# A change to a kernel

A Trainium2 kernel in Tile for eight cores. Each change is traced through the code before it is run; then its result is given, and at the end why.

## The inputs

From the reference program:

~~~python
kernel_name = 'mk_decoder_preln_d1_seqx_r4_f9f6ab'
~~~

The reference program's inputs, by name, type and shape, before any split over the cores:

~~~text
x: bfloat16 [8, 256, 256]
ctx_1024: bfloat16 [8, 256, 256]
L0_attn_Wq: bfloat16 [256, 256]
L0_attn_bq: bfloat16 [256]
L0_attn_Wk: bfloat16 [256, 256]
L0_attn_bk: bfloat16 [256]
L0_attn_Wv: bfloat16 [256, 256]
L0_attn_bv: bfloat16 [256]
L0_attn_Wo: bfloat16 [256, 256]
L0_attn_bo: bfloat16 [256]
L0_xattn_Wq: bfloat16 [256, 256]
L0_xattn_Wk: bfloat16 [256, 256]
L0_xattn_Wv: bfloat16 [256, 256]
L0_xattn_Wfc: bfloat16 [256, 256]
L0_ffn_gamma: bfloat16 [256]
L0_ffn_beta: bfloat16 [256]
L0_ffn_Wg: bfloat16 [8, 256]
L0_ffn_W1: bfloat16 [8, 256, 1024]
L0_ffn_b1: bfloat16 [8, 1024]
L0_ffn_W2: bfloat16 [8, 1024, 256]
L0_ffn_b2: bfloat16 [8, 256]
~~~

## The kernel

This version passes the check below.

~~~python
import numpy as np
import ml_dtypes
from concourse import bass, mybir
from concourse.libnrt import TRN2_NUM_CORES_PER_NODE as NODE
from concourse.libnrt import PhysicalAddress, get_dma_mask_from_physical, logical_to_physical_core_id
from concourse.kernels.custom_comms.operand import DstId, remote_transfer
F32 = mybir.dt.float32
BF = mybir.dt.bfloat16
I32 = mybir.dt.int32
U32 = mybir.dt.uint32
AF = mybir.ActivationFunctionType
OP = mybir.AluOpType
AX = mybir.AxisListType
ET = mybir.EngineType
P = 128
EPS = 1e-5
W = 256
def input_shard_spec():
    ax = ("core_a", "core_b", "hbm")
    return {"x": (ax, None, None), "ctx_1024": (ax, None, None)}
def kernel(tc, ins, outs):
    nc = tc.nc
    with (
        tc.sbuf_pool(name="sb", bufs=1) as sb,
        tc.sbuf_pool(name="rot", bufs=4) as rot,
        tc.psum_pool(name="ps", bufs=6) as ps,
    ):
        body(tc, nc, ins, outs[0], sb, rot, ps)
def body(tc, nc, ins, out, sb, rot, ps):
    V, S, G, T, SY = nc.vector, nc.scalar, nc.gpsimd, nc.tensor, nc.sync
    g = lambda n: ins["L0_" + n]
    cb_ = np.zeros((P, 392), np.float32)
    cb_[:, 0:128] = np.eye(128)
    cb_[:, 128:256] = np.kron(np.eye(8), np.ones((16, 16)))
    cb_[:, 256:264] = np.kron(np.eye(8), np.ones((16, 1)))
    cb_[:, 264:392] = np.triu(np.ones((128, 128)), 1)
    cdram = nc.inline_tensor(cb_.astype(ml_dtypes.bfloat16), name="consts_bf")
    iodram = nc.inline_tensor(np.tile(np.arange(1, W + 1), (P, 1)).astype(ml_dtypes.bfloat16), name="consts_io")
    def bank(dt=F32, shape=None):
        return ps.tile(shape or [P, 512], dt, name="bank", tag="bank")
    def ld(eng, name, shape, src, dt=BF):
        t = sb.tile(shape, dt, name=name)
        eng.dma_start(out=t[:], in_=src)
        return t
    nat = lambda ap: ap.rearrange("(t p) d -> p t d", p=P)
    row = lambda ap: ap.rearrange("(o d) -> o d", o=1)
    S.preload_act_table_set("natural_log_exp_and_others")
    pid = nc.partition_id()
    with tc.manual_schedule():
        def ldT(name, src):
            t = sb.tile([P, 2, 256], BF, name=name)
            SY.dma_start_transpose(out=t[:], in_=src)
            return t
        xs = ld(SY, "xs", [P, 2, 256], nat(ins["x"][0, :, :]))
        cst = ld(S, "cst", [P, 392], cdram[:, :])
        ident, ltri = cst[:, 0:128], cst[:, 264:392]
        wk_n = ld(SY, "wk_n", [P, 2, 256], nat(g("attn_Wk")[:, :]))
        wv_n = ld(SY, "wv_n", [P, 2, 256], nat(g("attn_Wv")[:, :]))
        wq_n = ld(SY, "wq_n", [P, 2, 256], nat(g("attn_Wq")[:, :]))
        cx = ld(SY, "cx", [P, 2, 256], nat(ins["ctx_1024"][0, :, :]))
        wkv = sb.tile([P, 2, 2, 256], BF, name="wkv")
        SY.dma_start(out=wkv[:, :, 0, :], in_=nat(g("xattn_Wk")[:, :]))
        SY.dma_start(out=wkv[:, :, 1, :], in_=nat(g("xattn_Wv")[:, :]))
        wo_n = ld(SY, "wo_n", [P, 2, 256], nat(g("attn_Wo")[:, :]))
        woT = ldT("woT", g("attn_Wo")[:, :])
        qm = sb.tile([P, 2, 2, 256], BF, name="qm")
        SY.dma_start(out=qm[:, :, 0, :], in_=nat(g("xattn_Wq")[:, :]))
        wfc = sb.tile([P, 2, 272], BF, name="wfc")
        SY.dma_start(out=wfc[:, :, 0:256], in_=nat(g("xattn_Wfc")[:, :]))
        wxT = ldT("wxT", g("xattn_Wq")[:, :])
        wfT = ldT("wfT", g("xattn_Wfc")[:, :])
        iota = ld(SY, "iota", [P, W], iodram[:, :])
        ones = sb.tile([P, 512], BF, name="ones")
        V.memset(ones[:], 1.0)
        brow = sb.tile([P, 4, 256], BF, name="brow")
        V.memset(brow[:], 0.0)
        vin = sb.tile([P, 256], BF, name="vin")
        V.memset(vin[:], 0.0)
        b2n = sb.tile([P, 256], BF, name="b2n")
        V.memset(b2n[:], 0.0)
        b1t = sb.tile([P, 8, P], BF, name="b1t")
        V.memset(b1t[:], 0.0)
        def brow_ld(i, n):
            G.dma_start(out=brow[0:1, i, :], in_=row(g(n)[:]))
        brow_ld(0, "attn_bk")
        brow_ld(2, "attn_bv")
        brow_ld(1, "attn_bq")
        w1 = [sb.tile([P, 2, 1024], BF, name=f"w1_{e}") for e in range(8)]
        w2 = [sb.tile([P, 8, 256], BF, name=f"w2_{e}") for e in range(8)]
        b7 = sb.tile([P, 256], BF, name="b7")
        for e in range(8):
            if e == 5:
                SY.dma_start(out=b7[:], in_=g("ffn_b2")[7:8, :].to_broadcast([P, 256]))
            SY.dma_start(out=w1[e][:], in_=g("ffn_W1")[e, :, :].rearrange("(k p) f -> p k f", p=P))
            SY.dma_start(out=w2[e][:], in_=g("ffn_W2")[e, :, :].rearrange("(k p) d -> p k d", p=P))
        onef = sb.tile([P, P], F32, name="onef")
        V.memset(onef[:], 1.0)
        ye = [sb.tile([P, 2, W], BF, name=f"ye{i}") for i in range(2)]
        yT = sb.tile([P, 2, 512 + W], BF, name="yT")
        hh = [sb.tile([P, 8, W], BF, name=f"hh{i}") for i in range(2)]
        y7 = sb.tile([P, 2, 256], BF, name="y7")
        every = sb.tile([P, 8, 512], BF, name="every")
        fsel = sb.tile([P, 8, W], BF, name="fsel")
        def warm(n):
            pw = bank()
            for _ in range(n):
                T.matmul(pw[:], ones[:, 0:P], ones[:], start=True, stop=True)
        def T2(name, w=256, dt=BF):
            return sb.tile([P, 2, w], dt, name=name)
        mhalf = sb.tile([P, 2], F32, name="mhalf")
        G.memset(mhalf[:], -0.5)
        def cb(name, val):
            t = sb.tile([P, 1], F32, name=name)
            V.memset(t[:], float(val))
            return t[:]
        LN16 = float(0.5 * np.log(65536.0))
        c_eps, c_eps10, c_den = cb("c_eps", EPS), cb("c_eps10", 1e-10 / 1.00001), cb("c_den", 1e-6)
        def rsq(dst, src, bias, tag):
            l = rot.tile(list(src.shape), F32, name="l", tag="rsq" + tag)
            S.activation(l[:], src, AF.Ln, bias=bias)
            S.activation(dst, l[:], AF.Exp, scale=-0.5)
        def transp(src):
            pt = bank(BF, [P, 2, 256])
            for t in range(2):
                for k in range(2):
                    T.transpose(pt[:, k, t * P:(t + 1) * P], src[:, t, k * P:(k + 1) * P], ident)
            return pt
        warm(6)
        mv = sb.tile([P, 2, 2], F32, name="mv")
        rstd = sb.tile([P, 2], F32, name="rstd")
        h, xc = T2("h"), T2("xc")
        hT = sb.tile([P, 2, 2, P], BF, name="hT")
        wkT = T2("wkT")
        sts = []
        for t in range(2):
            st = rot.tile([P, 6], F32, name="st")
            V.bn_stats(st[:], xs[:, t, :])
            sts.append(st)
        for t in range(2):
            V.bn_aggr(mv[:, t, :], sts[t][:])
        rsq(rstd[:], mv[:, :, 1], c_eps, "a")
        brow_ld(3, "attn_bo")
        G.dma_start(out=vin[0:8, :], in_=g("ffn_Wg")[:, :])
        G.dma_start(out=vin[8:9, :], in_=row(g("ffn_gamma")[:]))
        G.dma_start(out=vin[9:10, :], in_=row(g("ffn_beta")[:]))
        G.dma_start(out=b2n[0:8, :], in_=g("ffn_b2")[:, :])
        G.dma_start(out=b1t[0:8, :, :], in_=g("ffn_b1")[:, :].rearrange("e (k f) -> k e f", f=P))
        G.memset(yT[:], 0.0)
        G.memset(y7[:], 0.0)
        for t in range(2):
            V.tensor_scalar(xc[:, t, :], xs[:, t, :], mv[:, t, 0:1], None, OP.subtract)
        wqT, wvT, cT = T2("wqT"), T2("wvT"), T2("cT")
        pt = transp(wk_n)
        S.copy(wkT[:], pt[:])
        ptv = transp(wv_n)
        for t in range(2):
            V.tensor_scalar(h[:, t, :], xc[:, t, :], rstd[:, t:t + 1], None, OP.mult)
        for t in range(2):
            ph_ = bank(BF, [P, 2, P])
            for k in range(2):
                T.transpose(ph_[:, k, :], h[:, t, k * P:(k + 1) * P], ident)
            (V.tensor_copy if t == 0 else S.copy)(hT[:, t, :, :], ph_[:])
        S.copy(wvT[:], ptv[:])
        pt = transp(wq_n)
        V.tensor_copy(wqT[:], pt[:])
        small = ps.tile([P, 256], F32, name="small", tag="small", bufs=1)
        o1 = ones[:, 0:P]
        kr, ke, vs, qr, qe = T2("kr"), T2("ke"), T2("vs"), T2("qr"), T2("qe")
        m_ = sb.tile([P, 256], F32, name="phi_m")
        r_ = sb.tile([P, 256], F32, name="phi_r")
        rq = T2("phi_q", dt=F32)
        pk = []
        for t in range(2):
            pk.append(bank())
            for k in range(2):
                T.matmul(pk[t][:, 0:256], hT[:, t, k, :], wkT[:, k, :], start=(k == 0), stop=False)
            T.matmul(pk[t][:, 0:256], o1, brow[:, 0, :], start=False, stop=True)
        ptc = transp(cx)
        pv = [bank(F32, [P, 256]) for _ in range(2)]
        for t in range(2):
            for k in range(2):
                T.matmul(pv[t][:], hT[:, t, k, :], wvT[:, k, :], start=(k == 0), stop=False)
            T.matmul(pv[t][:], o1, brow[:, 2, :], start=False, stop=True)
        for k in range(2):
            for c in range(2):
                T.matmul(small[:, k:k + 1], wo_n[:, c, k * P:(k + 1) * P], ones[:, 0:1], start=(c == 0), stop=(c == 1))
        pq = [bank(F32, [P, 256]) for _ in range(2)]
        for m in range(2):
            for k in range(2):
                T.matmul(pq[m][:], wqT[:, k, m * P:(m + 1) * P], hT[:, :, k, :], start=(k == 0), stop=False)
            T.matmul(pq[m][:], brow[:, 1, m * P:(m + 1) * P], ones[:, 0:256], start=False, stop=True)
        for k in range(2):
            T.matmul(small[:, 16 + k * 10:26 + k * 10], vin[:, k * P:(k + 1) * P], ident[:, 0:10], start=True, stop=True)
            T.matmul(small[:, 36 + k:37 + k], brow[:, 3, k * P:(k + 1) * P], ident[:, 0:1], start=True, stop=True)
        wom = sb.tile([P, 2], F32, name="wom")
        boc, bocc = sb.tile([P, 2], F32, name="boc"), sb.tile([P, 2], F32, name="bocc")
        cols = sb.tile([P, 2, 10], F32, name="cols")
        V.tensor_scalar(m_[:], pk[0][:, 0:256], 0.0, None, OP.min)
        S.activation(r_[:], pk[1][:, 0:256], AF.Relu, scale=-1.0)
        V.tensor_scalar(kr[:, 0, :], pk[0][:, 0:256], 0.0, None, OP.max)
        S.activation(ke[:, 0, :], m_[:], AF.Exp)
        S.activation(ke[:, 1, :], r_[:], AF.Exp, scale=-1.0)
        V.tensor_scalar(kr[:, 1, :], pk[1][:, 0:256], 0.0, None, OP.max)
        V.tensor_copy(vs[:, 0, :], pv[0][:])
        S.copy(vs[:, 1, :], pv[1][:])
        V.tensor_copy(cT[:], ptc[:])
        for m in range(2):
            S.activation(rq[:, m, :], pq[m][:], AF.Relu, scale=-1.0)
        for m in range(2):
            S.activation(qe[:, m, :], rq[:, m, :], AF.Exp, scale=-1.0)
        V.tensor_scalar(wom[:], small[:, 0:2], 1.0 / 256, None, OP.mult)
        V.tensor_copy(boc[:], small[:, 36:38])
        bob = sb.tile([P, 2], BF, name="bob")
        V.tensor_copy(bob[:], boc[:])
        V.tensor_scalar(qr[:, 0, :], pq[0][:], 0.0, None, OP.max)
        S.activation(qr[:, 1, :], pq[1][:], AF.Relu)
        V.tensor_copy(cols[:], small[:, 16:36].rearrange("p (k e) -> p k e", k=2))
        gam = sb.tile([P, 2], F32, name="gam")
        gb = sb.tile([P, 2, 17], F32, name="gb")
        G.memset(gb[:, :, 8:9], 1.0 / 256)
        G.tensor_scalar(gam[:], cols[:, :, 8], float(1.00001 ** -0.5), None, OP.mult)
        bet = cols[:, :, 9]
        for k in range(2):
            G.tensor_scalar(gb[:, k, 0:8], cols[:, k, 0:8], gam[:, k:k + 1], None, OP.mult)
            G.tensor_scalar(gb[:, k, 9:17], cols[:, k, 0:8], cols[:, k, 9:10], None, OP.mult)
        wocT = T2("wocT")
        G.tensor_scalar(wocT[:, 0, :], woT[:, 0, :], wom[:, 0:1], None, OP.subtract)
        kvm = sb.tile([P, 2, 2, P], BF, name="kvm")
        pz = bank(F32, [P, 512])
        kparts = [(x, t) for t in range(2) for x in (kr, ke)]
        for m in range(2):
            mm = slice(m * P, (m + 1) * P)
            for i, (x, t) in enumerate(kparts):
                T.matmul(pz[:, 256 + m:257 + m], x[:, t, mm], ones[:, 0:1], start=(i == 0), stop=(i == 3))
            for i, (x, t) in enumerate(kparts):
                T.matmul(pz[:, mm], x[:, t, mm], vs[:, t, mm], start=(i == 0), stop=(i == 3))
        pc = [bank() for _ in range(2)]
        for t in range(2):
            for k in range(2):
                T.matmul(pc[t][:], cT[:, k, t * P:(t + 1) * P], wkv[:, k, :, :].rearrange("p a b -> p (a b)"), start=(k == 0), stop=(k == 1))
        mask = cst[:, 128:256]
        zs = sb.tile([P, 2], F32, name="zs")
        V.tensor_copy(zs[:], pz[:, 256:258])
        for m in range(2):
            V.tensor_tensor(kvm[:, m, 0, :], pz[:, m * P:(m + 1) * P], mask, OP.mult)
            V.tensor_scalar(kvm[:, m, 1, :], mask, zs[:, m:m + 1], None, OP.mult)
        nk = sb.tile([P, 2], F32, name="nk")
        nkm = sb.tile([P, 2], F32, name="nkm")
        rk = sb.tile([P, 2], BF, name="rk")
        for t in range(2):
            junk = rot.tile([P, 256], F32, name="junk")
            S.activation(junk[:], pc[t][:, 0:256], AF.Square, accum_out=nk[:, t:t + 1])
        vvs = []
        for t in range(2):
            vv = rot.tile([P, 256], F32, name="vv")
            V.tensor_copy(vv[:], pc[t][:, 256:512])
            vvs.append(vv)
        V.tensor_scalar(nkm[:], nk[:], 1e-24, None, OP.max)
        G.tensor_tensor(rk[:], nkm[:], mhalf[:], OP.pow)
        G.tensor_scalar(wocT[:, 1, :], woT[:, 1, :], wom[:, 1:2], None, OP.subtract)
        pns = []
        for m in range(2):
            pn = bank(F32, [P, 2, 256])
            for j in (1, 0):
                for x in (qe, qr):
                    T.matmul(pn[:, j, :], kvm[:, m, j, :], x[:, m, :], start=(x is qe), stop=(x is qr))
            pns.append(pn)
        oT = T2("oT")
        den, rd = T2("den", dt=F32), T2("rd", dt=F32)
        for m in range(2):
            S.activation(den[:, m, :], pns[m][:, 1, :], AF.Ln, bias=c_den)
        for m in range(2):
            S.activation(rd[:, m, :], den[:, m, :], AF.Exp, scale=-1.0)
        prod = T2("prod")
        gT = sb.tile([P, 2, 2, 17], BF, name="gT")
        V.tensor_copy(gT[:, 0, :, :], gb[:])
        V.tensor_tensor(prod[:, 0, :], pc[0][:, 0:256], vvs[0][:], OP.mult)
        V.tensor_tensor(prod[:, 1, :], pc[1][:, 0:256], vvs[1][:], OP.mult)
        V.tensor_tensor(gT[:, 1, :, :], gb[:], gT[:, 0, :, :], OP.subtract)
        G.tensor_copy(fsel[:], ident[:, 0:8].unsqueeze(2).to_broadcast([P, 8, W]))
        G.memset(hh[1][:], 0.0)
        for y in ye:
            G.memset(y[:], 0.0)
        pa = ps.tile([P, 2, 256], F32, name="pa", tag="acc", bufs=1)
        for t in range(2):
            T.matmul(pa[:, t, :], ident, xs[:, t, :], start=(t == 0), stop=False, skip_group_check=True)
            T.matmul(pa[:, t, :], ident, cx[:, t, :], start=False, stop=False, skip_group_check=True)
            T.matmul(pa[:, t, :], o1, brow[:, 3, :], start=False, stop=False, skip_group_check=True)
        xT, xsq = T2("x1cT"), T2("xsq")
        pxs = []
        for c in range(2):
            px = bank()
            for t in range(2):
                T.matmul(px[:, t * P:(t + 1) * P], xc[:, t, c * P:(c + 1) * P], ident, start=(t == 0), stop=False, skip_group_check=True)
            pxs.append(px)
        for k in range(2):
            T.matmul(small[:, 40:41], o1, bob[:, k:k + 1], start=(k == 0), stop=(k == 1))
        for j in range(2):
            for k in range(2):
                T.matmul(small[:, 48:65], o1, gT[:, j, k, :], start=(j + k == 0), stop=(j + k == 2))
        for k in range(2):
            T.matmul(small[:, 208 + k * 8:216 + k * 8], b2n[:, k * P:(k + 1) * P], ident[:, 0:8], start=True, stop=True)
        V.scalar_tensor_tensor(bocc[:], small[:, 40:41].to_broadcast([P, 2]), -1.0 / 256, boc[:], OP.mult, OP.add)
        gsb = sb.tile([P, 8], F32, name="gsb")
        cbias = sb.tile([P, 8], F32, name="cbias")
        for m in range(2):
            for t in range(2):
                T.matmul(small[:, 96 + m:97 + m], prod[:, t, m * P:(m + 1) * P], rk[:, t:t + 1], start=(t == 0), stop=(t == 1))
        for m in range(2):
            for j in range(2):
                for k in range(2):
                    T.matmul(small[:, 66 + m * 9:75 + m * 9], wfT[:, k, m * P:(m + 1) * P], gT[:, j, k, 0:9], start=(j + k == 0), stop=(j + k == 2))
        V.tensor_tensor(oT[:, 0, :], pns[0][:, 0, :], rd[:, 0, :], OP.mult)
        V.tensor_tensor(oT[:, 1, :], pns[1][:, 0, :], rd[:, 1, :], OP.mult)
        for m in range(2):
            for c in range(2):
                T.matmul(pxs[c][:, 0:256], wocT[:, m, c * P:(c + 1) * P], oT[:, m, :], start=False, stop=(m == 1), skip_group_check=True)
        kvc = sb.tile([P, 2], F32, name="kvc")
        for t in range(2):
            for m in range(2):
                T.matmul(pa[:, t, :], oT[:, m, t * P:(t + 1) * P], woT[:, m, :], start=False, stop=(m == 1), skip_group_check=True)
        V.tensor_copy(kvc[:], small[:, 96:98])
        V.tensor_scalar(xT[:, 0, :], pxs[0][:, 0:256], bocc[:, 0:1], None, OP.add)
        S.activation(xT[:, 1, :], pxs[1][:, 0:256], AF.Identity, bias=bocc[:, 1:2])
        V.tensor_copy(wfc[:, :, 256:265], small[:, 66:84].rearrange("p (m e) -> p m e", m=2))
        wxqT = T2("wxqT")
        for m in range(2):
            V.tensor_scalar(wxqT[:, m, :], wxT[:, m, :], kvc[:, m:m + 1], None, OP.mult)
        for c in range(2):
            V.tensor_tensor(xsq[:, c, :], xT[:, c, :], xT[:, c, :], OP.mult)
        x2 = T2("x2", dt=F32)
        y1 = T2("y1", dt=F32)
        z = T2("z")
        mv2 = sb.tile([P, 2, 2], F32, name="mv2")
        nq = sb.tile([P, 2], F32, name="nq")
        rn = sb.tile([P, 2], F32, name="rn")
        s2 = sb.tile([P, 2], F32, name="s2")
        s3 = sb.tile([P, 2], F32, name="s3")
        lg = T2("lg", 8, F32)
        r0 = T2("r0", 9, F32)
        poq = [bank(F32, [P, 256]) for _ in range(2)]
        for t in range(2):
            for c in range(2):
                T.matmul(poq[t][:], xT[:, c, t * P:(t + 1) * P], qm[:, c, 0, :], start=(c == 0), stop=(c == 1))
        S.copy(y1[:], pa[:])
        for t in range(2):
            junk = rot.tile([P, 256], F32, name="junk")
            S.activation(junk[:], poq[t][:], AF.Square, accum_out=nq[:, t:t + 1])
        pms = []
        for c in range(2):
            pm_ = bank()
            for m in range(2):
                T.matmul(pm_[:, 0:256], wxqT[:, m, c * P:(c + 1) * P], wfc[:, m, 0:256], start=(m == 0), stop=(m == 1))
            pms.append(pm_)
        for u in range(2):
            for c in range(2):
                T.matmul(small[:, 104 + u:105 + u], xsq[:, c, u * P:(u + 1) * P], ones[:, 0:1], start=(c == 0), stop=(c == 1))
        mg = sb.tile([P, 2, 9], BF, name="mg")
        pmg = small[:, 224:242].rearrange("p (c e) -> p c e", c=2)
        for c in range(2):
            for m in range(2):
                T.matmul(pmg[:, c, :], wxqT[:, m, c * P:(c + 1) * P], wfc[:, m, 256:265], start=(m == 0), stop=(m == 1))
        ve1 = sb.tile([P, 2], F32, name="ve1")
        iv1 = sb.tile([P, 2], F32, name="iv1")
        lb1 = sb.tile([P, 2], F32, name="lb1")
        V.tensor_copy(qm[:, 0, 1, :], pms[0][:, 0:256])
        V.tensor_scalar(ve1[:], small[:, 104:106], 1.0 / 256, EPS, OP.mult, OP.add)
        V.tensor_copy(mg[:], pmg)
        V.reciprocal(iv1[:], ve1[:])
        S.copy(qm[:, 1, 1, :], pms[1][:, 0:256])
        pom = bank(F32, [P, 2, 256])
        for t in range(2):
            for c in range(2):
                T.matmul(pom[:, t, :], xT[:, c, t * P:(t + 1) * P], qm[:, c, 1, :], start=(c == 0), stop=(c == 1))
        S.activation(lb1[:], ve1[:], AF.Ln)
        for t in range(2):
            V.tensor_scalar(nq[:, t:t + 1], nq[:, t:t + 1], iv1[:, t:t + 1], 1e-24, OP.mult, OP.max)
        V.tensor_scalar(lb1[:], lb1[:], -0.5, LN16, OP.mult, OP.add)
        for t in range(2):
            S.activation(rn[:, t:t + 1], nq[:, t:t + 1], AF.Ln, scale=65536.0)
        for t in range(2):
            S.activation(rn[:, t:t + 1], rn[:, t:t + 1], AF.Exp, scale=-0.5, bias=lb1[:, t:t + 1])
        V.tensor_scalar(gsb[:], small[:, 48:56], -1.0, None, OP.mult)
        V.tensor_copy(cbias[:], small[:, 57:65])
        pr = small[:, 112:148].rearrange("p (t e) -> p t e", t=2)
        for t in range(2):
            tt = slice(t * P, (t + 1) * P)
            for j in range(2):
                for k in range(2):
                    T.matmul(pr[:, t, 0:9], cT[:, k, tt], gT[:, j, k, 0:9], start=(j + k == 0), stop=False)
            for j in range(2):
                for k in range(2):
                    T.matmul(pr[:, t, 0:9], xT[:, k, tt], gT[:, j, k, 0:9], start=False, stop=(j + k == 2))
            for k in range(2):
                T.matmul(pr[:, t, 9:18], xT[:, k, tt], mg[:, k, :], start=(k == 0), stop=(k == 1))
        warm(13)
        sts = [rot.tile([P, 6], F32, name="st") for _ in range(2)]
        for t in range(2):
            V.scalar_tensor_tensor(x2[:, t, :], pom[:, t, :], rn[:, t:t + 1], y1[:, t, :], OP.mult, OP.add)
        for t in range(2):
            V.bn_stats(sts[t][:], x2[:, t, :])
        V.tensor_copy(r0[:], pr[:, :, 0:9])
        for t in range(2):
            V.bn_aggr(mv2[:, t, :], sts[t][:])
        rsq(s2[:], mv2[:, :, 1], c_eps10, "b")
        for t in range(2):
            V.scalar_tensor_tensor(r0[:, t, :], pr[:, t, 9:18], rn[:, t:t + 1], r0[:, t, :], OP.mult, OP.add)
        for t in range(2):
            V.scalar_tensor_tensor(r0[:, t, 0:8], gsb[:], r0[:, t, 8:9], r0[:, t, 0:8], OP.mult, OP.add)
        nms = sb.tile([P, 2], F32, name="nms")
        V.scalar_tensor_tensor(nms[:], mv2[:, :, 0], -1.0, s2[:], OP.mult, OP.mult)
        S.activation(z[:, 0, :], x2[:, 0, :], AF.Identity, scale=s2[:, 0:1], bias=nms[:, 0:1])
        S.preload_act_table_set("gelu_apprx_tanh_and_others")
        G.tensor_scalar(z[:, 1, :], x2[:, 1, :], s2[:, 1:2], nms[:, 1:2], OP.mult, OP.add)
        a3 = sb.tile([P, 2], F32, name="a3")
        c3 = sb.tile([P, 2], F32, name="c3")
        G.tensor_scalar(a3[:], mv2[:, :, 1], EPS, None, OP.add)
        G.tensor_tensor(s3[:], a3[:], mhalf[:], OP.pow)
        G.tensor_scalar(a3[:], s3[:], 1.0, None, OP.add)
        G.tensor_tensor(c3[:], s3[:], mv2[:, :, 0], OP.mult)
        G.tensor_scalar(c3[:], c3[:], -1.0, None, OP.mult)
        mx = T2("mx", 8, F32)
        ix = T2("ix", 8, U32)
        io8 = sb.tile([P, 8], F32, name="io8")
        V.tensor_scalar(io8[:], iota[:, 0:8], -1.0, None, OP.add)
        for t in range(2):
            V.scalar_tensor_tensor(lg[:, t, :], r0[:, t, 0:8], s2[:, t:t + 1], cbias[:], OP.mult, OP.add)
        for t in range(2):
            V.max(mx[:, t, :], lg[:, t, :])
        for t in range(2):
            V.max_index(ix[:, t, :], mx[:, t, :], lg[:, t, :])
        io8b = io8[:].unsqueeze(1).to_broadcast([P, 2, 8])
        oh = sb.tile([P, 2, 2, 8], F32, name="oh")
        for j in range(2):
            V.tensor_tensor(oh[:, j, :, :], io8b, ix[:, :, j:j + 1].to_broadcast([P, 2, 8]), OP.is_equal)
        cs = T2("cs", 24)
        sel = cs[:, :, 16:24]
        V.tensor_tensor(sel, oh[:, 0, :, :], oh[:, 1, :, :], OP.add)
        pp = small[:, 160:208]
        T.matmul(pp[:, 0:8], ltri, sel[:, 0, :], start=True, stop=True)
        T.matmul(pp[:, 8:16], ltri, sel[:, 1, :], start=True, stop=False)
        T.matmul(pp[:, 8:16], ones[:, 0:P], sel[:, 0, :], start=False, stop=True)
        for t in range(2):
            T.matmul(pp[:, 16:24], ones[:, 0:P], sel[:, t, :], start=(t == 0), stop=(t == 1))
        pos = T2("pos", 8, F32)
        ci = sb.tile([1, 8], I32, name="ci")
        ci2 = sb.tile([1, 8], I32, name="ci2")
        V.tensor_scalar(ci[0:1, 0:8], pp[0:1, 16:24], 1.0, None, OP.max)
        V.scalar_tensor_tensor(pos[:], pp[:, 0:16].rearrange("p (t e) -> p t e", t=2), 1.0, sel, OP.add, OP.mult)
        warm(3)
        WHY = "sums of 0/1 selections of this core's 256 tokens"
        engs = {"pe": (T, ET.PE), "act": (S, ET.Activation), "dve": (V, ET.DVE)}
        r1, r2, rB = {}, {}, {}
        def load_counts(key):
            eng, et = engs[key]
            k1, kw, k2 = eng.to_reg(1), eng.to_reg(W), eng.to_reg(2)
            _, cnt = nc.values_load_multi_w_load_instructions(ci[0:1, :], engines=[et], min_val=1, max_val=256, skip_runtime_bounds_check_because=WHY)
            for e in range(8):
                r1[key, e], r2[key, e] = eng.shape_register(e), eng.shape_register(8 + e)
            u = [(k1, k1)] * 3
            def move(*es):
                eng.move_shape(
                    [r[key, e] for e in es for r in (r1, r2)],
                    [s for e in es for s in ([(k1, cnt[e])] + u, [(k1, cnt[e]), (kw, k2)] + u[:2])],
                )
            def rest():
                for e in (1, 3, 5):
                    move(e, e + 1)
                move(7)
                if key != "act":
                    rB[key] = eng.shape_register(16)
                    eng.move_shape([rB[key]], [[(k1, (cnt[7] + 127) // 128 * 255 - 254)] + u])
            move(0)
            return rest
        def d1(ap, key, e):
            return ap.shape_from_register(r1[key, e])
        def d2(ap, key, e):
            return ap.shape_from_register(r2[key, e])
        acc = [None, None]
        def onehot(e, eng):
            pm_ = rot.tile([P, 2, W], BF, name="pm", bufs=6)
            for t in range(2):
                eng.tensor_scalar(pm_[:, t, :], iota[:], pos[:, t, e:e + 1], None, OP.is_equal)
            return pm_
        def gather_mm(e, pm_):
            px = [bank(F32, [P, W]) for _ in range(2)]
            for k in range(2):
                for t in range(2):
                    T.matmul(d1(px[k][:], "pe", e), z[:, t, k * P:(k + 1) * P], d1(pm_[:, t, :], "pe", e), start=(t == 0), stop=(t == 1))
            return px
        def gather_ev(e, px):
            xg = rot.tile([P, 2, W], BF, name="xg", bufs=2)
            V.tensor_scalar(d1(xg[:, 0, :], "dve", e), d1(px[0][:], "dve", e), gam[:, 0:1], bet[:, 0:1], OP.mult, OP.add)
            S.activation(d1(xg[:, 1, :], "act", e), d1(px[1][:], "act", e), AF.Identity, scale=gam[:, 1:2], bias=bet[:, 1:2])
            return xg
        def l1(e, xg, b):
            ph = bank(F32, [P, 2, W])
            T.matmul(d2(ph[:], "pe", e), b1t[:, e, :], d2(fsel[:, 2 * b:2 * b + 2, :], "pe", e), start=True, stop=False, skip_group_check=True)
            for j in range(2):
                f = 2 * b + j
                for k in range(2):
                    T.matmul(d1(ph[:, j, :], "pe", e), w1[e][:, k, f * P:(f + 1) * P], d1(xg[:, k, :], "pe", e), start=False, stop=(k == 1), skip_group_check=True)
            S.activation(d2(hh[e % 2][:, 2 * b:2 * b + 2, :], "act", e), d2(ph[:], "act", e), AF.Gelu_apprx_tanh)
        def l2(e, py, d):
            for f in range(8):
                T.matmul(d1(py[:, d, :], "pe", e), w2[e][:, f, d * P:(d + 1) * P], d1(hh[e % 2][:, f, :], "pe", e), start=(f == 0), stop=(f == 7))
        def y_ev(e, py, d):
            S.activation(d1(ye[e % 2][:, d, :], "act", e), d1(py[:, d, :], "act", e), AF.Identity, bias=b2c[:, d, e:e + 1])
        def place(e):
            V.tensor_copy(yT[:, :, bass.ds(off[e], W)], ye[e % 2][:])
        ys = sb.tile([P, 4, 256], BF, name="ys")
        GT = sb.tile([P, 6, 2, P], BF, name="GT")
        ex = T2("ex", 8, F32)
        ssum = sb.tile([P, 2], F32, name="ssum")
        dn = sb.tile([P, 2], F32, name="dn")
        gt = sb.tile([P, 2, 2], F32, name="gt")
        g7 = sb.tile([P, 2], F32, name="g7")
        posc = sb.tile([P, 2, 2, 2], F32, name="posc")
        pw = [T2(f"pw{i}", W) for i in range(3)]
        res = T2("res", dt=F32)
        b2c = T2("b2c", 8, F32)
        def prefix():
            V.tensor_tensor_scan(cs[:, 0, 1:9], ones[:, 0:8], cs[:, 0, 16:24], 0.0, OP.mult, OP.add)
            V.tensor_tensor_scan(cs[:, 1, 1:9], ones[:, 0:8], cs[:, 1, 16:24], 0.0, OP.mult, OP.add)
        th = T2("th", 8, F32)
        def softmax_a():
            V.tensor_tensor(th[:], mx[:], mx[:, :, 0:1].to_broadcast([P, 2, 8]), OP.subtract)
        def softmax_b():
            V.tensor_scalar(ex[:], th[:], -1.0, 1.0, OP.mult, OP.add)
            V.reciprocal(ex[:], ex[:])
            V.scalar_tensor_tensor(ex[:], th[:], 1.0, ex[:], OP.add, OP.mult)
            V.tensor_reduce(ssum[:], ex[:], AX.X, OP.add)
        def gates_a():
            offs = sb.tile([P, 8], F32, name="offs")
            pq2 = T2("pq2", 8, F32)
            pr2 = sb.tile([P, 2, 2, 7], F32, name="pr2")
            V.scalar_tensor_tensor(dn[:], ssum[:], 1e-9, ex[:, :, 1], OP.mult, OP.add)
            V.tensor_copy(offs[:], pp[:, 24:32])
            V.tensor_scalar(dn[:], dn[:], 1.0, None, OP.add)
            V.tensor_tensor(pq2[:], pos[:], offs[:].unsqueeze(1).to_broadcast([P, 2, 8]), OP.add)
            V.reciprocal(gt[:, 0, :], dn[:])
            for j in range(2):
                V.tensor_tensor(pr2[:, j, :, :], pq2[:, :, 0:7], oh[:, j, :, 0:7], OP.mult)
            V.tensor_tensor(gt[:, 1, :], gt[:, 0, :], ex[:, :, 1], OP.mult)
            V.tensor_reduce(posc[:, 0, :, :], pr2[:], AX.X, OP.add)
            V.tensor_scalar(posc[:, 1, :, :], posc[:, 0, :, :], -256.0, None, OP.add)
        def gates_b():
            g8 = sb.tile([P, 2], F32, name="g8")
            V.tensor_tensor(g7[:], oh[:, 0, :, 7], gt[:, 0, :], OP.mult)
            V.tensor_tensor(g8[:], oh[:, 1, :, 7], gt[:, 1, :], OP.mult)
            V.tensor_tensor(g7[:], g7[:], g8[:], OP.add)
        def scat(i, t):
            if True:
                tmp = rot.tile([P, 2, W], BF, name="ptmp", bufs=4)
                for j in range(2):
                    V.tensor_scalar(tmp[:, j, :], iota[:], posc[:, i, j, t:t + 1], gt[:, j, t:t + 1], OP.is_equal, OP.mult)
                G.tensor_tensor(pw[i][:, t, :], tmp[:, 0, :], tmp[:, 1, :], OP.add)
        def scat_last():
            for t in range(2):
                V.tensor_scalar(pw[2][:, t, :], iota[:], pos[:, t, 7:8], g7[:, t:t + 1], OP.is_equal, OP.mult)
        def scat_t(i):
            pt = bank(BF, [P, 2, 2, P])
            for j in range(2):
                for t in range(2):
                    T.transpose(pt[:, j, t, :], pw[i][:, t, j * P:(j + 1) * P], ident)
            S.copy(GT[:, 2 * i:2 * i + 2, :, :], pt[:])
        def back(i):
            pt = bank(BF, [P, 2, 256])
            for j in range(2):
                for d in range(2):
                    T.transpose(pt[:, j, d * P:(d + 1) * P], yT[:, d, (2 * i + j) * P:(2 * i + j + 1) * P], ident)
            V.tensor_copy(ys[:, 2 * i:2 * i + 2, :], pt[:])
        def accum(t, j, src, start=False, stop=False):
            T.matmul(acc[t][:], GT[:, j, t, :], src, start=start, stop=stop, skip_group_check=True)
        V.memset(cs[:, :, 0:1], 0.0)
        pm = [None] * 8
        pm[0] = onehot(0, V)
        rest = load_counts("pe")
        px = gather_mm(0, pm[0])
        warm(1)
        rest()
        rest = load_counts("dve")
        rest_a = load_counts("act")
        xg = gather_ev(0, px)
        rest()
        rest_a()
        pm[1] = onehot(1, V)
        for e in range(4, 8):
            pm[e] = onehot(e, G)
        G.memset(every[:, 0, 0:16], 0.0)
        for e in range(8):
            l1(e, xg, 0)
            l1(e, xg, 1)
            if e < 7:
                px = gather_mm(e + 1, pm[e + 1])
                xgn = gather_ev(e + 1, px)
            if e == 0:
                V.tensor_copy(b2c[:], small[:, 208:224].rearrange("p (k e) -> p k e", k=2))
                prefix()
                softmax_a()
                pm[2] = onehot(2, V)
            if e == 2:
                gates_a()
            if e in (3, 5):
                for t in range(2):
                    scat(e // 2 - 1, t)
            if e == 3:
                for t in range(2):
                    G.tensor_scalar(res[:, t, :], x2[:, t, :], a3[:, t:t + 1], c3[:, t:t + 1], OP.mult, OP.add)
            if e == 4:
                gates_b()
                scat_last()
            if e > 0:
                py = bank(F32, [P, 2, W])
                l2(e - 1, py, 0)
            if e < 7:
                l1(e, xg, 2)
            if e == 1:
                for t in range(2):
                    T.matmul(pp[:, 24:32], ones[:, 0:P], cs[:, t, 0:8], start=(t == 0), stop=(t == 1))
                V.tensor_copy(ci2[0:1, :], pp[0:1, 24:32])
                _, off = nc.values_load_multi_w_load_instructions(ci2[0:1, :], engines=[ET.DVE], min_val=0, max_val=512, skip_runtime_bounds_check_because=WHY)
                pm[3] = onehot(3, V)
            if e > 0:
                l2(e - 1, py, 1)
                for d in range(2):
                    y_ev(e - 1, py, d)
                place(e - 1)
            if e == 7:
                l1(e, xg, 2)
            l1(e, xg, 3)
            if e == 0:
                S.activation(th[:], th[:], AF.Tanh, scale=0.5)
            if e == 1:
                softmax_b()
            if e == 5:
                scat_t(0)
            if e == 6:
                scat_t(2)
            if e == 7:
                scat_t(1)
            xg = xgn
        pd = [bank(F32, [P, P]) for _ in range(2)]
        def l2_last(fs):
            for f in fs:
                for d in range(2):
                    T.matmul(pd[d][:], hh[1][:, f, 0:P], w2[7][:, f, d * P:(d + 1) * P], start=(f == 0), stop=(f == 7))
        dB = lambda ap, key: ap.shape_from_register(rB[key])
        l2_last(range(4))
        back(0)
        back(1)
        l2_last((4, 5))
        pe_ = bank(F32, [P, 256])
        T.matmul(dB(pe_[:], "pe"), fsel[:, 7, 0:P], dB(b2n[:], "pe"), start=True, stop=False)
        for f in range(8):
            T.matmul(dB(pe_[:], "pe"), hh[1][:, f, P:2 * P], dB(w2[7][:, f, :], "pe"), start=False, stop=(f == 7))
        l2_last((6, 7))
        for t in range(2):
            acc[t] = ps.tile([P, 256], F32, name="acc", tag=("acc", "small")[t], bufs=1)
        V.tensor_copy(dB(y7[:, 1, :], "dve"), dB(pe_[:], "dve"))
        for d in range(2):
            V.tensor_tensor(y7[:, 0, d * P:(d + 1) * P], pd[d][:], b7[:, d * P:(d + 1) * P], OP.add)
        fin = T2("fin")
        for t in range(2):
            for j in range(4):
                accum(t, j, ys[:, j, :], start=(j == 0))
            T.matmul(dB(acc[t][:], "pe"), GT[:, 5, t, :], dB(y7[:, 1, :], "pe"), start=False, stop=False, skip_group_check=True)
            accum(t, 4, y7[:, 0, :], stop=True)
            V.tensor_tensor(fin[:, t, :], acc[t][:], res[:, t, :], OP.add)
    with tc.collective(replica_groups=[list(range(8))], shared_outs=[every[:]], sems=7) as cc:
        send_to_rank0(tc, cc, every, fin)
    store = lambda eng, b, src: eng.dma_start(out=out[b, :, :].rearrange("(t p) d -> p t d", p=P), in_=src)
    with tc.If(pid == 0):
        store(SY, 0, fin[:])
        for b in (1, 2, 4, 6, 7, 3, 5):
            store(SY if b in (1, 6, 3) else S, b, every[:, b, :].rearrange("p (t d) -> p t d", t=2))
def send_to_rank0(tc, cc, every, fin):
    phys = lambda lg, slot: logical_to_physical_core_id(lg, slot, trn_type="TRN2")
    alike = all(phys(k, 0) == phys(k, 1) for k in range(NODE))
    for arm in tc.SwitchCoreId([ET.Pool], n=NODE if alike else 4 * NODE):
        slot = 0 if alike else arm.node_id_4 & 1
        lg = arm.logical % NODE
        rank = lg % 8
        first = lg - rank
        mask = lambda r: get_dma_mask_from_physical(phys(first + r, slot), phys(first, slot))
        if rank == 0:
            cc.wait_entry_barrier(synchronizes=[every[:]])
            for r in range(1, 8):
                cc.wait_inc(cc.sems[r - 1], bin(mask(r)).count("1"), acquire=[every[:, r, :]])
        else:
            to = PhysicalAddress.from_phys(phys(first, slot))
            cc.remote_dma_fused([
                remote_transfer(
                    dst_ids=[DstId(rid=to.rid, pnc=to.pnc)],
                    dma_engine_mask=mask(rank),
                    remote_sem=cc.sems[rank - 1].sem,
                    src=fin[:].rearrange("p t d -> p (t d)"),
                    dst=every[:, rank, :],
                )
            ])
~~~

## The check

Each version is built for the chip and then run in the instruction-level simulator with its race detector on. The run must end, and the outputs must be finite and agree with the reference within bounds. A version can fail by a data race, a semaphore race, a deadlock, NaN or inf, wrong values, a read of memory that it has not written, or a refusal by the build. The simulator fills memory that was never written with NaN and refuses most reads of bytes that still belong to an earlier tile. Tile gives a tile its slot at its first write; tiles of one tag take their slots in the order in which the code first writes them, while other ready work may be reordered; a deadlock over slots is found when the kernel is built.

## Change 1, to the kernel above

~~~diff
--- before.py
+++ after.py
@@ -67,9 +67,6 @@
         SY.dma_start(out=qm[:, :, 0, :], in_=nat(g("xattn_Wq")[:, :]))
         wfc = sb.tile([P, 2, 272], BF, name="wfc")
         SY.dma_start(out=wfc[:, :, 0:256], in_=nat(g("xattn_Wfc")[:, :]))
-        wxT = ldT("wxT", g("xattn_Wq")[:, :])
-        wfT = ldT("wfT", g("xattn_Wfc")[:, :])
-        iota = ld(SY, "iota", [P, W], iodram[:, :])
         ones = sb.tile([P, 512], BF, name="ones")
         V.memset(ones[:], 1.0)
         brow = sb.tile([P, 4, 256], BF, name="brow")
@@ -87,18 +84,18 @@
         brow_ld(1, "attn_bq")
         w1 = [sb.tile([P, 2, 1024], BF, name=f"w1_{e}") for e in range(8)]
         w2 = [sb.tile([P, 8, 256], BF, name=f"w2_{e}") for e in range(8)]
-        b7 = sb.tile([P, 256], BF, name="b7")
         for e in range(8):
-            if e == 5:
-                SY.dma_start(out=b7[:], in_=g("ffn_b2")[7:8, :].to_broadcast([P, 256]))
             SY.dma_start(out=w1[e][:], in_=g("ffn_W1")[e, :, :].rearrange("(k p) f -> p k f", p=P))
+            if e == 0:
+                wxT = ldT("wxT", g("xattn_Wq")[:, :])
+                wfT = ldT("wfT", g("xattn_Wfc")[:, :])
+                iota = ld(SY, "iota", [P, W], iodram[:, :])
             SY.dma_start(out=w2[e][:], in_=g("ffn_W2")[e, :, :].rearrange("(k p) d -> p k d", p=P))
         onef = sb.tile([P, P], F32, name="onef")
         V.memset(onef[:], 1.0)
         ye = [sb.tile([P, 2, W], BF, name=f"ye{i}") for i in range(2)]
         yT = sb.tile([P, 2, 512 + W], BF, name="yT")
         hh = [sb.tile([P, 8, W], BF, name=f"hh{i}") for i in range(2)]
-        y7 = sb.tile([P, 2, 256], BF, name="y7")
         every = sb.tile([P, 8, 512], BF, name="every")
         fsel = sb.tile([P, 8, W], BF, name="fsel")
         def warm(n):
@@ -145,8 +142,6 @@
         G.dma_start(out=vin[9:10, :], in_=row(g("ffn_beta")[:]))
         G.dma_start(out=b2n[0:8, :], in_=g("ffn_b2")[:, :])
         G.dma_start(out=b1t[0:8, :, :], in_=g("ffn_b1")[:, :].rearrange("e (k f) -> k e f", f=P))
-        G.memset(yT[:], 0.0)
-        G.memset(y7[:], 0.0)
         for t in range(2):
             V.tensor_scalar(xc[:, t, :], xs[:, t, :], mv[:, t, 0:1], None, OP.subtract)
         wqT, wvT, cT = T2("wqT"), T2("wvT"), T2("cT")
@@ -278,7 +273,6 @@
         V.tensor_tensor(prod[:, 1, :], pc[1][:, 0:256], vvs[1][:], OP.mult)
         V.tensor_tensor(gT[:, 1, :, :], gb[:], gT[:, 0, :, :], OP.subtract)
         G.tensor_copy(fsel[:], ident[:, 0:8].unsqueeze(2).to_broadcast([P, 8, W]))
-        G.memset(hh[1][:], 0.0)
         for y in ye:
             G.memset(y[:], 0.0)
         pa = ps.tile([P, 2, 256], F32, name="pa", tag="acc", bufs=1)
@@ -450,7 +444,7 @@
         warm(3)
         WHY = "sums of 0/1 selections of this core's 256 tokens"
         engs = {"pe": (T, ET.PE), "act": (S, ET.Activation), "dve": (V, ET.DVE)}
-        r1, r2, rB = {}, {}, {}
+        r1, r2 = {}, {}
         def load_counts(key):
             eng, et = engs[key]
             k1, kw, k2 = eng.to_reg(1), eng.to_reg(W), eng.to_reg(2)
@@ -467,9 +461,6 @@
                 for e in (1, 3, 5):
                     move(e, e + 1)
                 move(7)
-                if key != "act":
-                    rB[key] = eng.shape_register(16)
-                    eng.move_shape([rB[key]], [[(k1, (cnt[7] + 127) // 128 * 255 - 254)] + u])
             move(0)
             return rest
         def d1(ap, key, e):
@@ -509,14 +500,13 @@
         def place(e):
             V.tensor_copy(yT[:, :, bass.ds(off[e], W)], ye[e % 2][:])
         ys = sb.tile([P, 4, 256], BF, name="ys")
-        GT = sb.tile([P, 6, 2, P], BF, name="GT")
+        GT = sb.tile([P, 4, 2, P], BF, name="GT")
         ex = T2("ex", 8, F32)
         ssum = sb.tile([P, 2], F32, name="ssum")
         dn = sb.tile([P, 2], F32, name="dn")
         gt = sb.tile([P, 2, 2], F32, name="gt")
-        g7 = sb.tile([P, 2], F32, name="g7")
         posc = sb.tile([P, 2, 2, 2], F32, name="posc")
-        pw = [T2(f"pw{i}", W) for i in range(3)]
+        pw = [T2(f"pw{i}", W) for i in range(2)]
         res = T2("res", dt=F32)
         b2c = T2("b2c", 8, F32)
         def prefix():
@@ -533,43 +523,29 @@
         def gates_a():
             offs = sb.tile([P, 8], F32, name="offs")
             pq2 = T2("pq2", 8, F32)
-            pr2 = sb.tile([P, 2, 2, 7], F32, name="pr2")
+            pr2 = sb.tile([P, 2, 2, 8], F32, name="pr2")
             V.scalar_tensor_tensor(dn[:], ssum[:], 1e-9, ex[:, :, 1], OP.mult, OP.add)
             V.tensor_copy(offs[:], pp[:, 24:32])
             V.tensor_scalar(dn[:], dn[:], 1.0, None, OP.add)
             V.tensor_tensor(pq2[:], pos[:], offs[:].unsqueeze(1).to_broadcast([P, 2, 8]), OP.add)
             V.reciprocal(gt[:, 0, :], dn[:])
             for j in range(2):
-                V.tensor_tensor(pr2[:, j, :, :], pq2[:, :, 0:7], oh[:, j, :, 0:7], OP.mult)
+                V.tensor_tensor(pr2[:, j, :, :], pq2[:], oh[:, j, :, :], OP.mult)
             V.tensor_tensor(gt[:, 1, :], gt[:, 0, :], ex[:, :, 1], OP.mult)
             V.tensor_reduce(posc[:, 0, :, :], pr2[:], AX.X, OP.add)
             V.tensor_scalar(posc[:, 1, :, :], posc[:, 0, :, :], -256.0, None, OP.add)
-        def gates_b():
-            g8 = sb.tile([P, 2], F32, name="g8")
-            V.tensor_tensor(g7[:], oh[:, 0, :, 7], gt[:, 0, :], OP.mult)
-            V.tensor_tensor(g8[:], oh[:, 1, :, 7], gt[:, 1, :], OP.mult)
-            V.tensor_tensor(g7[:], g7[:], g8[:], OP.add)
         def scat(i, t):
             if True:
                 tmp = rot.tile([P, 2, W], BF, name="ptmp", bufs=4)
                 for j in range(2):
                     V.tensor_scalar(tmp[:, j, :], iota[:], posc[:, i, j, t:t + 1], gt[:, j, t:t + 1], OP.is_equal, OP.mult)
                 G.tensor_tensor(pw[i][:, t, :], tmp[:, 0, :], tmp[:, 1, :], OP.add)
-        def scat_last():
-            for t in range(2):
-                V.tensor_scalar(pw[2][:, t, :], iota[:], pos[:, t, 7:8], g7[:, t:t + 1], OP.is_equal, OP.mult)
         def scat_t(i):
             pt = bank(BF, [P, 2, 2, P])
             for j in range(2):
                 for t in range(2):
                     T.transpose(pt[:, j, t, :], pw[i][:, t, j * P:(j + 1) * P], ident)
             S.copy(GT[:, 2 * i:2 * i + 2, :, :], pt[:])
-        def back(i):
-            pt = bank(BF, [P, 2, 256])
-            for j in range(2):
-                for d in range(2):
-                    T.transpose(pt[:, j, d * P:(d + 1) * P], yT[:, d, (2 * i + j) * P:(2 * i + j + 1) * P], ident)
-            V.tensor_copy(ys[:, 2 * i:2 * i + 2, :], pt[:])
         def accum(t, j, src, start=False, stop=False):
             T.matmul(acc[t][:], GT[:, j, t, :], src, start=start, stop=stop, skip_group_check=True)
         V.memset(cs[:, :, 0:1], 0.0)
@@ -607,9 +583,6 @@
             if e == 3:
                 for t in range(2):
                     G.tensor_scalar(res[:, t, :], x2[:, t, :], a3[:, t:t + 1], c3[:, t:t + 1], OP.mult, OP.add)
-            if e == 4:
-                gates_b()
-                scat_last()
             if e > 0:
                 py = bank(F32, [P, 2, W])
                 l2(e - 1, py, 0)
@@ -636,36 +609,35 @@
             if e == 5:
                 scat_t(0)
             if e == 6:
-                scat_t(2)
-            if e == 7:
                 scat_t(1)
             xg = xgn
-        pd = [bank(F32, [P, P]) for _ in range(2)]
-        def l2_last(fs):
-            for f in fs:
-                for d in range(2):
-                    T.matmul(pd[d][:], hh[1][:, f, 0:P], w2[7][:, f, d * P:(d + 1) * P], start=(f == 0), stop=(f == 7))
-        dB = lambda ap, key: ap.shape_from_register(rB[key])
-        l2_last(range(4))
-        back(0)
-        back(1)
-        l2_last((4, 5))
-        pe_ = bank(F32, [P, 256])
-        T.matmul(dB(pe_[:], "pe"), fsel[:, 7, 0:P], dB(b2n[:], "pe"), start=True, stop=False)
-        for f in range(8):
-            T.matmul(dB(pe_[:], "pe"), hh[1][:, f, P:2 * P], dB(w2[7][:, f, :], "pe"), start=False, stop=(f == 7))
-        l2_last((6, 7))
         for t in range(2):
             acc[t] = ps.tile([P, 256], F32, name="acc", tag=("acc", "small")[t], bufs=1)
-        V.tensor_copy(dB(y7[:, 1, :], "dve"), dB(pe_[:], "dve"))
+        fin = T2("fin")
+        def back(pt, j, d):
+            T.transpose(pt[:, d * P:(d + 1) * P], yT[:, d, j * P:(j + 1) * P], ident)
+        pb = bank(BF, [P, 2, 256])
+        for j in range(2):
+            for d in range(2):
+                back(pb[:, j, :], j, d)
+        V.tensor_copy(ys[:, 0:2, :], pb[:])
+        py7 = [bank(F32, [P, W]) for _ in range(2)]
         for d in range(2):
-            V.tensor_tensor(y7[:, 0, d * P:(d + 1) * P], pd[d][:], b7[:, d * P:(d + 1) * P], OP.add)
-        fin = T2("fin")
-        for t in range(2):
-            for j in range(4):
+            for f in range(8):
+                T.matmul(d1(py7[d][:], "pe", 7), w2[7][:, f, d * P:(d + 1) * P], d1(hh[1][:, f, :], "pe", 7), start=(f == 0), stop=(f == 7))
+            V.tensor_scalar(yT[:, d, bass.ds(off[7], W)], py7[d][:], b2c[:, d, 7:8], None, OP.add)
+        for t in range(2):
+            for j in range(2):
                 accum(t, j, ys[:, j, :], start=(j == 0))
-            T.matmul(dB(acc[t][:], "pe"), GT[:, 5, t, :], dB(y7[:, 1, :], "pe"), start=False, stop=False, skip_group_check=True)
-            accum(t, 4, y7[:, 0, :], stop=True)
+        pbs = [bank(BF, [P, 256]) for _ in range(2)]
+        for d in range(2):
+            for j in range(2):
+                back(pbs[j], 2 + j, d)
+        S.copy(ys[:, 2, :], pbs[0][:])
+        V.tensor_copy(ys[:, 3, :], pbs[1][:])
+        for t in range(2):
+            for j in (2, 3):
+                accum(t, j, ys[:, j, :], stop=(j == 3))
             V.tensor_tensor(fin[:, t, :], acc[t][:], res[:, t, :], OP.add)
     with tc.collective(replica_groups=[list(range(8))], shared_outs=[every[:]], sems=7) as cc:
         send_to_rank0(tc, cc, every, fin)
~~~

### Trace

1. Diff in order.
 - `wxT`, `wfT`, `iota`: same SY queue, issued after `w1[0]` instead of before the expert weights.
 - `b7`, `y7` and its memset removed; memsets of `yT` and `hh[1]` removed.
 - `rB` and shape register 16 removed.
 - `GT` goes from 6 blocks to 4, `pw` from 3 tiles to 2.
 - `pr2` widens from 7 to 8 experts; `gates_b`, `scat_last`, `scat_t(2)` removed; `scat_t(1)` moves from e=7 to e=6.
 - Tail: `pd`/`pe_` replaced by `pb`, `py7` (two banks), `pbs` (two banks), all of tag "bank"; expert 7 now goes into `yT` at `off[7]` directly from PSUM; `accum` runs over j 0..3.

2. Moved loads. `wxT` is first read by `wxqT`, `wfT` by the matmuls into `small[:, 66+...]`, `iota` by `io8` and `onehot`. All come later in the code under the same names, so Tile orders each read after its DMA. The transposes stay on SY with `woT`, and no second transposing queue appears. Only timing moves.

3. `hh[1]` without its memset: is any column read that was not written? Writes are `d2(hh[e % 2][:, 2*b:2*b+2, :], "act", e)`, `cnt[e]` columns in each of two rows, for b=0..3. Reads in `l2` are `d1(hh[e % 2][:, f, :], "pe", e)`, `cnt[e]` columns. The new expert 7 loop reads `d1(hh[1][:, f, :], "pe", 7)`, again `cnt[7]`. The old reads of `hh[1][:, f, 0:P]` are gone, so the memset has no remaining reader.

4. `yT` without its memset. `place(e)` writes 256 columns at `off[e]` for e=0..6, and `off[e+1]-off[e]` is at most 256, so there is no gap. `place(0)` writes 0..255. The eight counts sum to 512 (256 tokens, two selections each), so `off[7] = 512 - cnt[7]`, at least 256. The new write covers `off[7]` to `off[7]+255`, with an end of at most 768, the size of the tile. Transposes read columns 0..511, all written by then. `pb` reads 0..255 before expert 7 lands, and since `off[7] >= 256` those columns are final.

5. `ye` keeps its memset, and `place` reads all 256 columns although `y_ev` writes `cnt[e]`; the rest are zeros or an earlier expert's values, overwritten in `yT` by the next expert or past 512.

6. Gates. `pq2[:]` is [P,2,8] and `oh[:, j, :, :]` is [P,2,8], matching `pr2[:, j]`. The reduction gives [P,2,2]. Positions are 1-based, up to 512; `posc[1]` subtracts 256, and `iota` runs over 1..256, which bf16 holds exactly. `pw[0]` is filled at e=3 and transposed at e=5; `pw[1]` is filled at e=5 and transposed at e=6. `GT[:, 2*i:2*i+2]` stays within 4 blocks.

7. Expert 7's new PSUM path. The writes are
 `T.matmul(d1(py7[d][:], "pe", 7), w2[7]..., d1(hh[1][:, f, :], "pe", 7), ...)`.
 `r1` has shape `[(k1, cnt[e])] + u`, so each matmul writes `cnt[7]` fp32 columns of the bank. The read is
 `V.tensor_scalar(yT[:, d, bass.ds(off[7], W)], py7[d][:], b2c[:, d, 7:8], None, OP.add)`.
 `py7[d][:]` carries no shape register: it reads all 256 columns. Two choices by 256 tokens over eight experts give about 64 for expert 7. With `cnt[7] = 64`, columns 0..63 belong to `py7` and columns 64..255 have never been written by it.

8. Does an earlier write close that? `py7` is a fresh tile of tag "bank" with six slots; its slot was held earlier by some `ph`, `px`, `py` or transpose tile. No memset or full-width matmul precedes the read: f=0 with `start=True` is also register-shaped. The Trainium skill's PSUM page states that `first_mm` clears only bits, and bytes the matmul does not write keep their old data. So columns 64..255 hold a former tile's data.

9. Does it matter that those columns are harmless arithmetically? They land in `yT` columns 512 and up, which no transpose reads, so outputs would agree if the read were allowed. The check, however, refuses most reads of bytes still belonging to an earlier tile. Only `cnt[7] = 256` on every core would avoid it, which ordinary routing does not give. The other evacuations match their writes: `d1(px[0][:], "dve", e)`, `d2(ph[:], "act", e)`, `d1(py[:, d, :], "act", e)`; the removed `dB(pe_[:], "dve")` did too.

10. Remaining places. Slots: `pb`, two `py7`, two `pbs` make five of six, first written in the order of the code, with earlier readers all issued; no cycle. `acc[1]` takes the slot of `small`, whose last readers (`b2c`, `offs`, `ci2`) lie far back. `accum` starts at j=0 and stops at j=3, one bank per t, with transposes in other banks, so no accumulation bits are cleared. `off` is loaded on DVE and used by V. `tensor_scalar` has one PSUM input and an SBUF bf16 output, which is legal. No dangling names: `b7`, `y7`, `rB` and `g7` have no remaining uses.

11. Weighing: data flow, ordering and slots hold on the printed lines. The one fault is the full-width read of `py7[d][:]` after a write of `cnt[7]` columns, present on every schedule. The forecast is a refusal in the simulator at that V instruction, as a read of bytes of an earlier tile. What remains uncertain is whether ownership is tracked per written byte for register-shaped writes.

Verdict before the run: it reads memory that it has not written, or goes out of bounds (chance of passing: 12 in 100).

### Result

The version read memory that it had not written, or went out of bounds.

~~~text
concourse.bass_interp.WorkerFailure: Worker process crashed during simulation: 1 (exit code 1), 2 (exit code 1), 3 (exit code 1), 4 (exit code 1), 5 (exit code 1), 6 (exit code 1), 7 (exit code 1), 8 (exit code 1)
Worker 1 raised RuntimeError: Attempt to read data for psum tensor bank_1264 (id: 91) accessed memory that's potentially conflicting with
- bank_484 (line 40, id: 24)
- bank_827 (line 40, id: 44)
- bank_1066 (line 40, 
~~~

## Trying a fix

Steps 7 to 9 found this fault. `bank_1264` is likely a `py7` tile; `bank_484`, `bank_827` and `bank_1066` are earlier tiles from `bank`, line 40. The list is cut. The repair reads `cnt[7]` columns into the fully written `ye[1]`, avoiding a shaped write at `off[7]`.

~~~diff
--- before.py
+++ after.py
@@ -626,5 +626,6 @@
             for f in range(8):
                 T.matmul(d1(py7[d][:], "pe", 7), w2[7][:, f, d * P:(d + 1) * P], d1(hh[1][:, f, :], "pe", 7), start=(f == 0), stop=(f == 7))
-            V.tensor_scalar(yT[:, d, bass.ds(off[7], W)], py7[d][:], b2c[:, d, 7:8], None, OP.add)
+            V.tensor_scalar(d1(ye[1][:, d, :], "dve", 7), d1(py7[d][:], "dve", 7), b2c[:, d, 7:8], None, OP.add)
+            V.tensor_copy(yT[:, d, bass.ds(off[7], W)], ye[1][:, d, :])
         for t in range(2):
             for j in range(2):
~~~

The PSUM read now has the width of the matmuls. The copy reads 256 defined columns of `ye[1]`; its tail falls at `yT` column 512 or later, which nothing reads. `place(5)` is the last earlier reader of `ye[1]` and precedes the new write. No tile or PSUM bank is added. The remaining risk is a second fault hidden in the new tail, such as its slots or the bare `yT`; the trace found neither, so a pass is likely. Chance of passing: 88 in 100.

The patched version passed the check.

The run confirms that the width of the `py7` read was the only fault the check stops at; so `bank_1264` was a `py7` tile, though the message does not tell which of the two. The patched version was not run on a chip. The patch cures the fault. It gives up the direct step from PSUM to `yT`: each `d` gains a copy through `ye[1]`. A full-width matmul into `py7[d]` before the shaped ones is another place, untested.

## Why change 1 failed

The rule comes from the check: most reads of bytes that still belong to an earlier tile are refused, and this V read was one. Before the change, `dB(pe_[:], "dve")` matched the width of its matmuls and `pd` was written at full width, so no evacuation of expert 7 read past its write.

On a chip the stale columns would do no harm. They would land in `yT` from `off[7] + cnt[7] = 512` upward, where no transpose reads. Only the checker objects.

The trace in hindsight. Steps 7 and 8 decided it, and they hold. The average of 64 recounts as 512 / 8, and the end of `yT` as 512 + 256 = 768. The doubt left in step 11, whether ownership follows the written bytes for register-shaped writes, is settled by the message together with the patched version's pass: the unwritten part counted as earlier tiles' data. Step 9's remark that the outputs would agree if the read were allowed was not run, but the column arithmetic supports it. The patched version's pass also bears out step 10 on the new tail's slots and accumulation.

To carry over. When a change evacuates a PSUM tile that was written through a shape register, check that the read takes no column that this tile has not written, even if the extra columns are never used later. A read whose register holds the same count meets this, and so does a write of the full width before the read.
